# A change to a kernel

A Trainium2 kernel in raw Bass for eight cores. Each change is traced through the code before it is run; then its result is given, and at the end why.

## The inputs

From the reference program:

~~~python
kernel_name = 'mk_prb_d1_jaxref_2048_3200f4'
def setup_inputs(seed: int = 0):
    np.random.seed(seed)
    _w = jnp.asarray
    def _L0_attn_setup():
        import jax, jax.numpy as jnp
        import numpy as np
        D = 2048
        key = jax.random.key(seed)
        ks = jax.random.split(key, 5)
        scale = 1.0 / np.sqrt(D)
        x = jax.random.normal(ks[0], (4, 4096, D), dtype=jnp.float32)
        Wq = jax.random.normal(ks[1], (D, D), dtype=jnp.float32) * scale
        Wk = jax.random.normal(ks[2], (D, D), dtype=jnp.float32) * scale
        Wv = jax.random.normal(ks[3], (D, D), dtype=jnp.float32) * scale
        Wo = jax.random.normal(ks[4], (D, D), dtype=jnp.float32) * scale
        return {'x': x, 'Wq': Wq, 'Wk': Wk, 'Wv': Wv, 'Wo': Wo}
    _L0_attn_in = _L0_attn_setup()
    def _L0_ffn_setup():
        import jax, jax.numpy as jnp
        import numpy as np
        EPS = 1e-08
        def _quantize(w):
            gamma = jnp.mean(jnp.abs(w))
            return jnp.clip(jnp.round(w / (gamma + EPS)), -1.0, 1.0)
        def _bitlinear(x, w):
            return jnp.matmul(x, _quantize(w).T)
        key = jax.random.key(seed)
        k1, k2, k3, k4 = jax.random.split(key, 4)
        d, h = (2048, 5632)
        x = jax.random.normal(k1, (4, 2048, d), dtype=jnp.float32)
        w1 = jax.random.normal(k2, (h, d), dtype=jnp.float32)
        w2 = jax.random.normal(k3, (h, d), dtype=jnp.float32)
        w3 = jax.random.normal(k4, (d, h), dtype=jnp.float32)
        return {'x': x, 'w1': w1, 'w2': w2, 'w3': w3}
    _L0_ffn_in = _L0_ffn_setup()
    _d = {
        "L0_attn_x": _L0_attn_in["x"],
        "L0_attn_Wq": _L0_attn_in["Wq"],
        "L0_attn_Wk": _L0_attn_in["Wk"],
        "L0_attn_Wv": _L0_attn_in["Wv"],
        "L0_attn_Wo": _L0_attn_in["Wo"],
        "L0_ffn_w1": _L0_ffn_in["w1"],
        "L0_ffn_w2": _L0_ffn_in["w2"],
        "L0_ffn_w3": _L0_ffn_in["w3"],
    }
    _x0 = _d["L0_attn_x"]
    _d["L0_attn_x"] = jax.random.normal(jax.random.fold_in(jax.random.key(seed), 1), (4, 8192, 2048), dtype=_x0.dtype)
    del _x0
    return _d
~~~

## The kernel

This version passes the check below. Parts that the changes do not touch are left out, as marked.

~~~python
import numpy as np
import ml_dtypes
from contextlib import ExitStack
import concourse.bass as bass
import concourse.mybir as mybir
from concourse.bass_utils import run_bass_kernel_spmd
F32 = mybir.dt.float32
BF16 = mybir.dt.bfloat16
F16 = mybir.dt.float16
FP8 = mybir.dt.float8e4
AF = mybir.ActivationFunctionType
ALU = mybir.AluOpType
AX = mybir.AxisListType.X
D = 2048
HH = 5632
NB = 4
SEQ = 8192
T = 4096
G = 4
GT = 1024
NSUB = 8
EC = 16
HC = 44
NP = HC // 2
NT = T // 128
FG = 8
FT = 512
DENOM = float(np.float32(np.sqrt(np.float32(2048.0))) / np.float32(8192.0))
N_EL = float(HH * D)
GRAM = [(i, c) for i in range(EC - 1, -1, -1) for c in range(i // 4 + 1)]
PASSES = len(GRAM) // 8
PROD = [(0, 0, 0), (1, 5, 5), (2, 4, 4), (3, 2, 1), (0, 1, 2), (2, 6, 3), (3, 3, 6)]
STOP = (1, 4, 5, 6)
SIDE = [("cast", w, b) for w in (2, 1, 0) for b in range(EC)]
# ... lines 35 to 44 left out
S_HALF = len(SIDE)
SIDE += [("cast", 3, b) for b in range(EC // 2, EC)] + [("tern", 2, b) for b in range(NP, HC)]
NS = len(SIDE)
POS_Z, POS_A, POS_F, POS_O = 4, 20, 20 + 3 * G * EC, 20 + 3 * G * EC + 3 * NP
POS_END = POS_O + 7
A_FIN = 22
J_FIN = 4
def side_until(pos):
# ... lines 53 to 56 left out
    if pos < POS_F:
# ... lines 58 to 60 left out
        return S_ABS12 + -(-(S_T12 - S_ABS12) * (a - 3 * A_FIN - 3) // (3 * (G * EC - 1 - A_FIN)))
    if pos < POS_O:
        j = pos - POS_F + 1
        if j <= 3 * J_FIN + 3:
            return min(S_ABS3, S_T12 + -(-(S_ABS3 - S_T12) * j // (3 * J_FIN)))
        return S_ABS3 + -(-(S_HALF - S_ABS3) * (j - 3 * J_FIN - 3) // (3 * (NP - 1 - J_FIN)))
    return S_HALF + -(-(NS - S_HALF) * (pos - POS_O + 1) // 7)
def side_at(pos):
    return range(side_until(pos - 1) if pos else 0, side_until(pos))
def is_act(j):
    return SIDE[j][0] != "tern"
ACT_NO = [sum(is_act(i) for i in range(j)) for j in range(NS + 1)]
CAST_NO = [sum(SIDE[i][0] == "cast" for i in range(j)) for j in range(NS + 1)]
TERN_NO = [sum(SIDE[i][0] == "tern" for i in range(j)) for j in range(NS + 1)]
N12 = 2 * NP
WO_E = [(0, 3), (3, 6), (6, 9), (9, 12), (12, 14), (14, 16)]
O_UNITS = [("w3", k, u) for k in range(4) for u in range(2)] + [("wo", k, 0) for k in range(6)]
O_UNITS += [("w3", k, u) for k in range(4, 7) for u in range(2)]
NO = len(O_UNITS)
UPG = N12 + 2 * NO
WT = 4
O_END = {0: 2, 1: 4, 2: 6, 3: 8, "wo": 14, 4: 16, 5: 18, 6: 20}
J_A, J_F = side_until(POS_A - 1) + 3, side_until(POS_F - 1) - 3
SLOT, SLOT_NO, SLOT_PREV = [], [], []
for j in range(NS):
    free = [s for s in range(4 if J_A <= j < J_F else 3)]
    used = {s: max([i for i in range(j) if SLOT[i] == s], default=-1) for s in free}
    s = min(free, key=lambda k: used[k])
    SLOT_NO.append(SLOT.count(s) + 1)
    SLOT.append(s)
    SLOT_PREV.append(used[s])
def build_nc():
    nc = bass.Bass("TRN2", target_bir_lowering=False)
    xin = nc.dram_tensor("xin", [T, D], F32, kind="ExternalInput").ap()
    xprev = nc.dram_tensor("xprev", [T, D], F32, kind="ExternalInput").ap()
    wq_b = nc.dram_tensor("wq_b", [EC, 128, D], F32, kind="ExternalInput").ap()
    wk_b = nc.dram_tensor("wk_b", [EC, 128, D], F32, kind="ExternalInput").ap()
    wk_n = nc.dram_tensor("wk_n", [EC, 128, D], F32, kind="ExternalInput").ap()
    wv_b = nc.dram_tensor("wv_b", [EC, 128, D], F32, kind="ExternalInput").ap()
    wo_b = nc.dram_tensor("wo_b", [EC, 128, D], F32, kind="ExternalInput").ap()
    w1_b = nc.dram_tensor("w1_b", [HC, 128, D], F32, kind="ExternalInput").ap()
    w2_b = nc.dram_tensor("w2_b", [HC, 128, D], F32, kind="ExternalInput").ap()
    w3_b = nc.dram_tensor("w3_b", [HC, 128, D], F32, kind="ExternalInput").ap()
    eye_bi = nc.dram_tensor("eye_bi", [128, 128], BF16, kind="ExternalInput").ap()
    out = nc.dram_tensor("out", [T, D], F32, kind="ExternalOutput").ap()
    s_wqkv = nc.dram_tensor("s_wqkv", [3, EC, 128, D], BF16, kind="Internal").ap()
    s_wo = nc.dram_tensor("s_wo", [2, 128, EC * 1024], BF16, kind="Internal").ap()
    s_w12 = nc.dram_tensor("s_w12", [NP, 2, 128, 7 * 1024], FP8, kind="Internal").ap()
    s_w3 = nc.dram_tensor("s_w3", [2, 7, 2, 128, 11 * 512], FP8, kind="Internal").ap()
    s_xnT = nc.dram_tensor("s_xnT", [G, 128, EC * GT], F16, kind="Internal").ap()
    s_vh = nc.dram_tensor("s_vh", [G, 128, EC * GT], BF16, kind="Internal").ap()
    cast_src = [wq_b, wk_b, wv_b, wo_b]
    tern_src = [w1_b, w2_b, w3_b]
    MAP = 16512
    K = 1024
    def at(name, cols, dt, off):
        return nc.alloc_sbuf_tensor_at(name, [128, cols], dt, offset=MAP + off)
    sr = [at(f"sr{i}", D, F32, (169 * K + i * 8 * K) if i < 3 else 160 * K) for i in range(4)]
    slow = at("slow", D, FP8, 193 * K)
    sco = [at(f"sco{i}", D, BF16, 195 * K + i * 4 * K) for i in range(2)]
    sto = [at(f"sto{i}", 7 * 1024, FP8, 100 * K + i * 7 * K) for i in range(2)]
    sto3 = [at(f"sto3{i}", 7 * 512, FP8, 56 * K + i * 3584) for i in range(2)]
    xn = [at(f"xn{n}", D, F16, n * 4 * K) for n in range(NT)]
    gl_off = [sum(k // 4 + 1 for k in range(i)) * 512 for i in range(EC + 1)]
    gl = at("gl", gl_off[EC], BF16, 128 * K)
    gu_off = [sum(3 - k // 4 for k in range(i)) * 512 for i in range(EC + 1)]
    gu = at("gu", gu_off[EC], BF16, 64 * K)
    wvr = [at(f"wvr{i}", D, BF16, 88 * K + i * 4 * K) for i in range(3)]
    wkn = [at(f"wkn{i}", D, F32, 100 * K + i * 8 * K) for i in range(2)]
    xp = [at(f"xp{i}", D, F32, 128 * K + i * 8 * K) for i in range(5)] + sr[:3]
    xf = [at(f"xf{i}", D, F32, i * 8 * K) for i in range(3)]
    xt = [at(f"xt{i}", D, F16, 24 * K + i * 4 * K) for i in range(2)]
    sones = at("sones", GT, BF16, 203 * K)
    xnT = [at("xnT0", EC * GT, F16, 32 * K), at("xnT1", EC * GT, F16, 128 * K)]
    wr = [at(f"wr{i}", D, BF16, (116 * K + i * 4 * K) if i < 3 else (88 * K + (i - 3) * 4 * K))
          for i in range(6)]
    qb = [at(f"qb{i}", GT, BF16, 64 * K + i * 2 * K) for i in range(2)]
    kb = [at(f"kb{i}", GT, BF16, 68 * K + i * 2 * K) for i in range(2)]
    kvb = at("kvb", GT, F32, 72 * K)
    kvt = at("kvt", GT, F32, 76 * K)
    vhr = [at(f"vhr{i}", GT, BF16, 80 * K + i * 2 * K) for i in range(3)]
    X = at("X", 7 * 2048, F16, 0)
    wt = [at(f"wt{i}", 7 * 1024, FP8, 28 * K + i * 7 * K) for i in range(WT)]
    wtb = [at(f"wtb{i}", 3 * 1024, BF16, 28 * K + i * 7 * K) for i in range(WT)]
    HS = NP * 256
# ... lines 146 to 156 left out
    S = 205 * K
# ... lines 158 to 163 left out
    tall = at("tall", 4, F32, S + 1664)
    tneg = at("tneg", 4, F32, S + 1696)
    epst = at("epst", 1, F32, S + 1728)
    stats = [at(f"stats{i}", 24, F32, S + 1760 + i * 96) for i in range(2)]
# ... lines 168 to 171 left out
    def hs(place, j):
        t, p = (hidA, place) if place < 4 else (hidB, place - 4)
        return t[:, p * HS + j * 256:p * HS + (j + 1) * 256]
    def f2t(r, i):
        return (s1[0], s5[0], u2[0], s7[0]) if i == 0 else ob[r > 0]
    with ExitStack() as ctx:
        e = ctx.enter_context
        psA = e(nc.psum_tensor("psA", [128, 2048], F32))
        psB = e(nc.psum_tensor("psB", [128, 2048], F32))
        psX = [psA, psB]
        def bank(b):
            return psX[b // 4][:, (b % 4) * 512:(b % 4 + 1) * 512]
        def sem(name):
            return e(nc.semaphore(name))
        def sems(name, n):
            return [sem(f"{name}{i}") for i in range(n)]
        eye_ld = sem("eye_ld")
        xp_ld, xm_ld = sems("xp_ld", 8), sems("xm_ld", 3)
        wv_ld, wkn_ld = sems("wv_ld", 3), sems("wkn_ld", 2)
        sd_ld, sc_st = sems("sd_ld", 4), sems("sc_st", 2)
        st_st, st3_st = sems("st_st", 2), sems("st3_st", 2)
        wr_ld = sems("wr_ld", 6)
        xnT_st, vh_st = sems("xnT_st", 2), sems("vh_st", 3)
        X_ld, vhat_ld = sem("X_ld"), sem("vhat_ld")
        wt_ld, xr_ld, out_st = sems("wt_ld", WT), sems("xr_ld", 8), sems("out_st", 8)
        consts = sem("consts")
        ln_stat, ln_aggr, ln_rec, ln_nb = sem("ln_stat"), sem("ln_aggr"), sem("ln_rec"), sem("ln_nb")
        gram_evD, mir_evD = sem("gram_evD"), sem("mir_evD")
        z_ev, carry0 = sem("z_ev"), sem("carry0")
        t_low, side_d, t_sum = sem("t_low"), sem("side_d"), sem("t_sum")
        fin_sum, fin_t = sem("fin_sum"), sem("fin_t")
        kv_mul, kv_scan, kv_car, vh = sem("kv_mul"), sem("kv_scan"), sem("kv_car"), sem("vh")
        x_sum = sem("x_sum")
        f_u2, f_v22, f_c22, f_c12, f_c21 = [sem(n) for n in ("f_u2", "f_v22", "f_c22", "f_c12", "f_c21")]
        hid11, hid_w, h_sum = sem("hid11"), sem("hid_w"), sem("h_sum")
        o_u2, o_u7, o_v22, o_x = sem("o_u2"), sem("o_u7"), sem("o_v22"), sem("o_x")
        out_sum = sem("out_sum")
        ln_std, ln_norm = sem("ln_std"), sem("ln_norm")
        side_a = sem("side_a")
        gram_evA, mir_evA, tp_ev = sem("gram_evA"), sem("mir_evA"), sem("tp_ev")
        q_cp, k_cp = sem("q_cp"), sem("k_cp")
        f_s1, f_s5, f_s7, f_sg11, f_sg = sem("f_s1"), sem("f_s5"), sem("f_s7"), sem("f_sg11"), sem("f_sg")
        o_s1, o_s5 = sem("o_s1"), sem("o_s5")
        gram_mm, mir_mm, z_mm, tp_mm = sem("gram_mm"), sem("mir_mm"), sem("z_mm"), sem("tp_mm")
        w_mm, fin_mm, f_mm, o_mm = sem("w_mm"), sem("fin_mm"), sem("f_mm"), sem("o_mm")
        def unit_used(q, n):
            g, k = n // UPG, n % UPG
            if k < N12:
                q.wait_ge(f_mm, 7 * (g * NP + k // 2 + 1))
            else:
                q.wait_ge(o_mm, g * 2 * NO + k - N12 + 1)
        def side_done(q, j):
            if is_act(j):
                q.wait_ge(side_a, ACT_NO[j] + 1)
            else:
                q.wait_ge(side_d, TERN_NO[j] + 1)
        def cast_stored(q, k):
            q.wait_ge(sc_st[k % 2], 16 * (k // 2 + 1))
        def casts_stored(q, k):
            cast_stored(q, k)
            cast_stored(q, k - 1)
        def sync_program(q):
            def x_load(n):
                if n >= 3:
                    q.wait_ge(ln_norm, NT + n - 2)
                q.dma_start(out=xf[n % 3][:], in_=xin[n * 128:(n + 1) * 128, :]).then_inc(xm_ld[n % 3], 16)
            def wv_load(ec):
                cast_stored(q, ec)
                if ec >= 3:
                    q.wait_ge(z_mm, 4 * (ec - 2))
                q.dma_start(out=wvr[ec % 3][:], in_=s_wqkv[2, ec]).then_inc(wv_ld[ec % 3], 16)
            def wkn_load(ec):
                if ec >= 2:
                    q.wait_ge(z_ev, 4 * (ec - 1))
                q.dma_start(out=wkn[ec % 2][:], in_=wk_n[ec]).then_inc(wkn_ld[ec % 2], 16)
            def w_load(a, pi):
                ec, i = a % EC, 3 * a + pi
                if i >= 6:
                    q.wait_ge(w_mm, i - 5)
                elif i >= 3:
                    q.wait_ge(z_mm, 4 * EC)
                if a < EC:
                    if pi == 0:
                        cast_stored(q, 2 * EC + ec)
                    elif pi == 1:
                        cast_stored(q, EC + ec)
                q.dma_start(out=wr[i % 6][:], in_=s_wqkv[pi, ec]).then_inc(wr_ld[i % 6], 16)
            def vh_store(a):
                q.wait_ge(vh, a + 1)
                q.dma_start(out=s_vh[a // EC][:, (a % EC) * GT:(a % EC + 1) * GT],
                            in_=vhr[a % 3][:]).then_inc(vh_st[a % 3], 16)
            def X_load(g):
                src = s_xnT[g // 2].rearrange("p (d t) -> p d t", d=EC)
                for place in range(4):
                    dh, th = place // 2, place % 2
                    t0 = (g % 2) * FT + th * 256
                    q.dma_start(out=X[:, place * 2048:(place + 1) * 2048].rearrange("p (d t) -> p d t", d=8),
                                in_=src[:, 8 * dh:8 * dh + 8, t0:t0 + 256]).then_inc(X_ld, 16)
            def vhat_load(g):
                q.dma_start(out=vhat[:].rearrange("p (e t) -> p e t", e=EC),
                            in_=s_vh[g // 2].rearrange("p (e t) -> p e t", e=EC)[:, :, (g % 2) * FT:(g % 2 + 1) * FT]
                            ).then_inc(vhat_ld, 16)
            def xr_load(r):
                g, p = r // 2, r % 2
                for i in range(2):
                    for b in range(4):
                        row = g * FT + (b // 2) * 256 + i * 128
                        col = p * 1024 + (b % 2) * 512
                        if r:
                            q.wait_ge(out_st[4 * i + b], 16 * r)
                        q.dma_start(out=xr[r > 0][i][b][:], in_=xin[row:row + 128, col:col + 512]
                                    ).then_inc(xr_ld[4 * i + b], 16)
# ... lines 284 to 328 left out
            for a in range(G * EC):
                v = EC + a
                if a % EC == 0:
                    g = a // EC
                    q.wait_ge(tp_ev, 2 * NSUB * (g + 1))
                    for i in range(4):
                        q.dma_start(out=s_xnT[g][:, i * 4 * GT:(i + 1) * 4 * GT],
                                    in_=xnT[g % 2][:, i * 4 * GT:(i + 1) * 4 * GT]).then_inc(xnT_st[g % 2], 16)
                if a + 1 < G * EC:
                    for pi in range(3):
# ... lines 339 to 352 left out
            for g in range(FG):
                for n in range(g * UPG + (0 if g else WT), g * UPG + N12):
                    unit_load(n)
                for p in range(2):
# ... lines 357 to 359 left out
                    if p == 0:
# ... lines 361 to 364 left out
                        vhat_load(g)
                    if g == 0 and p == 1:
                        side_done(q, NS - 1)
                        q.wait_ge(side_a, ACT_NO[NS])
                    xr_load(2 * g + p)
                    for n in range(n0 + 4, n0 + 8):
                        unit_load(n)
                    if p == 1 and g + 1 < FG:
                        if g == 0:
                            q.wait_ge(xnT_st[1], 2 * 64)
# ... lines 375 to 377 left out
        def tensor_program(q):
            def gram_mms(p, u, n):
                i, c = GRAM[8 * p + u]
                w = 512 if c < i // 4 else (i % 4 + 1) * 128
                return q.matmul(bank(u)[:, 0:w], xn[n][:, i * 128:(i + 1) * 128],
                                xn[n][:, c * 512:c * 512 + w], start=(n == 0), stop=(n == NT - 1))
            def transposes(v):
                n, h = v // 2, v % 2
                q.wait_ge(ln_norm, NT + n + 1)
                if v:
                    q.wait_ge(tp_ev, v)
                for k in range(8):
                    c = 8 * h + k
                    ins = q.matmul(psB[:, 1024 + k * 128:1152 + k * 128], xt[n % 2][:, c * 128:(c + 1) * 128],
                                   eyeB[:], start=True, stop=True)
                ins.then_inc(tp_mm, 1)
            def project(ps, off, w, x):
                for d in range(16):
                    for h in range(2):
                        ins = q.matmul(ps[:, off + h * 512:off + (h + 1) * 512],
                                       w[:, d * 128:(d + 1) * 128],
                                       x[:, d * GT + h * 512:d * GT + (h + 1) * 512],
                                       start=(d == 0), stop=(d == 15))
                return ins
            q.wait_ge(eye_ld, 16)
            q.wait_ge(consts, 3)
            for p in range(PASSES):
                for n in range(NT - 4):
                    if p == 0:
                        q.wait_ge(ln_norm, n + 1)
                    for u in range(8):
                        if p and n == 0:
                            q.wait_ge((gram_evA, gram_evD)[u % 2], 4 * (p - 1) + u // 2 + 1)
                        gram_mms(p, u, n)
                if p == 0:
# ... lines 413 to 443 left out
            for a in range(G * EC):
# ... lines 445 to 468 left out
                if a == A_FIN:
                    q.wait_ge(fin_t, 2)
            for g in range(FG):
                last = (g + 1) * NP
                q.wait_ge(x_sum, 4 * (g + 1))
                for j in range(NP):
# ... lines 475 to 495 left out
                    for k, (b, pa, pb) in enumerate(PROD):
# ... lines 497 to 506 left out
                        elif k == 3:
# ... lines 508 to 511 left out
                            if n == J_FIN:
                                q.wait_ge(fin_t, 4)
                        elif k == 4:
                            q.wait_ge(f_s1, n + 1)
# ... lines 516 to 528 left out
                for p in range(2):
                    r = 2 * g + p
                    for o, (what, k, u) in enumerate(O_UNITS):
# ... lines 532 to 565 left out
                        else:
                            e0, e1 = WO_E[k]
                            if k == 0 and p == 0:
                                q.wait_ge(vhat_ld, 16 * (g + 1))
                            for b in (0, 2, 1, 3):
# ... lines 571 to 580 left out
                                for ee in range(e0, e1):
                                    for i in range(2):
                                        t0 = ee * FT + th * 256 + i * 128
                                        w0 = (ee - e0) * 1024 + c * 512
                                        ins = q.matmul(bank(4 * i + b), vhat[:, t0:t0 + 128],
                                                       wtb[n % WT][:, w0:w0 + 512],
                                                       start=(b == 1 and ee == 0),
                                                       stop=(b == 1 and ee == EC - 1),
                                                       skip_group_check=True)
                        ins.then_inc(o_mm, 1)
        def vector_program(q):
            def ln_stats(n):
                i = n - NT
                src = xp[n % 8] if n < NT else xf[i % 3]
                if n < NT:
                    q.wait_ge(xp_ld[n % 8], 16 * (n // 8 + 1))
                else:
                    q.wait_ge(xm_ld[i % 3], 16 * (i // 3 + 1))
                if n >= 2:
                    q.wait_ge(ln_aggr, n - 1)
                for j in range(4):
                    q.bn_stats(stats[n % 2][:, j * 6:(j + 1) * 6],
                               src[:, j * 512:(j + 1) * 512]).then_inc(ln_stat, 1)
                q.wait_ge(ln_stat, 4 * (n + 1))
                if n >= 2:
                    q.wait_ge(ln_nb, n - 1)
                    q.wait_ge(ln_std, n - 1)
                q.bn_aggr(mv[n % 2][:], stats[n % 2][:]).then_inc(ln_aggr, 1)
            def ln_scale(n):
                q.wait_ge(ln_std, n + 1)
                if n >= 2:
                    q.wait_ge(ln_norm, n - 1)
                q.reciprocal(rs[n % 2][:], sd[n % 2][:]).then_inc(ln_rec, 1)
                q.wait_ge(ln_rec, n + 1)
                q.tensor_scalar(nb[n % 2][:], mv[n % 2][:, 0:1], rs[n % 2][:], -1.0,
                                ALU.mult, ALU.mult).then_inc(ln_nb, 1)
            def ternary(j):
                _, m, b = SIDE[j]
                d = TERN_NO[j]
                q.wait_ge(sd_ld[SLOT[j]], 16 * SLOT_NO[j])
                if d == 0:
                    q.wait_ge(fin_t, 2)
                    q.wait_ge(z_ev, 4 * EC)
                if m == 2 and b == 0:
                    q.wait_ge(fin_t, 4)
                    q.wait_ge(w_mm, 3 * 3 * EC)
                    q.wait_ge(xnT_st[0], 2 * 64)
                if d:
                    q.wait_ge(side_d, d)
                q.tensor_scalar(slow[:], sr[SLOT[j]][:], tneg[:, m:m + 1], None, ALU.is_lt,
                                saturate=False).then_inc(t_low, 1)
                q.wait_ge(t_low, d + 1)
                if m < 2:
                    tile = 2 * (b // 2) + m
                    w = sto[tile % 2]
                    dst = w[:, (b % 2) * 2048:(b % 2 + 1) * 2048]
                    if b % 2 == 0 and tile >= 2:
                        q.wait_ge(st_st[tile % 2], 16 * (tile // 2))
                else:
                    tile = N12 + b
                    w = sto3[b % 2]
                    dst = w[:, 0:2048]
                    if b >= 2:
                        q.wait_ge(st3_st[b % 2], 16 * (b // 2))
                q.scalar_tensor_tensor(dst, sr[SLOT[j]][:], tall[:, m:m + 1], slow[:],
                                       ALU.is_gt, ALU.subtract, saturate=False).then_inc(side_d, 1)
                if m < 2 and b % 2 == 0:
                    return
                q.wait_ge(side_d, d + 1)
                s = [w[:, k * len_:(k + 1) * len_] for len_ in (1024 if m < 2 else 512,) for k in range(7)]
                if m < 2:
                    q.tensor_tensor(s[4], s[2], s[3], ALU.add, saturate=False).then_inc(t_sum, 1)
                    q.wait_ge(t_sum, 4 * tile + 1)
                    q.tensor_tensor(s[5], s[4], s[0], ALU.subtract, saturate=False).then_inc(t_sum, 1)
                    q.tensor_tensor(s[2], s[0], s[2], ALU.subtract, saturate=False).then_inc(t_sum, 1)
                    q.wait_ge(t_sum, 4 * tile + 2)
                    q.tensor_tensor(s[6], s[1], s[5], ALU.subtract, saturate=False).then_inc(t_sum, 1)
                else:
                    q.tensor_tensor(s[4], s[1], s[0], ALU.subtract, saturate=False).then_inc(t_sum, 1)
                    q.wait_ge(t_sum, 4 * tile + 1)
                    q.tensor_tensor(s[5], s[3], s[4], ALU.subtract, saturate=False).then_inc(t_sum, 1)
                    q.tensor_tensor(s[1], s[3], s[1], ALU.subtract, saturate=False).then_inc(t_sum, 1)
                    q.wait_ge(t_sum, 4 * tile + 2)
                    q.tensor_tensor(s[6], s[2], s[5], ALU.subtract, saturate=False).then_inc(t_sum, 1)
            def side(pos):
                for j in side_at(pos):
                    if not is_act(j):
                        ternary(j)
            def thresholds(m0, m1, src):
                q.tensor_scalar(tall[:, m0:m1], src, 0.5 / N_EL, 0.5e-8, ALU.mult,
                                ALU.add).then_inc(fin_t, 1)
                q.wait_ge(fin_t, 1 if m0 == 0 else 3)
                q.tensor_scalar(tneg[:, m0:m1], tall[:, m0:m1], -1.0, None, ALU.mult).then_inc(fin_t, 1)
            def X_sums(g):
                s = [X[:, k * 2048:(k + 1) * 2048] for k in range(7)]
                q.wait_ge(X_ld, 64 * (g + 1))
                q.tensor_tensor(s[4], s[1], s[0], ALU.subtract).then_inc(x_sum, 1)
                q.wait_ge(x_sum, 4 * g + 1)
                q.tensor_tensor(s[5], s[3], s[4], ALU.subtract).then_inc(x_sum, 1)
                q.tensor_tensor(s[1], s[3], s[1], ALU.subtract).then_inc(x_sum, 1)
                q.wait_ge(x_sum, 4 * g + 2)
                q.tensor_tensor(s[6], s[2], s[5], ALU.subtract).then_inc(x_sum, 1)
# ... lines 683 to 691 left out
                q.wait_ge(h_sum, 4 * n + 1)
                q.tensor_tensor(hs(5, j), hs(4, j), hs(0, j), ALU.subtract).then_inc(h_sum, 1)
                q.tensor_tensor(hs(2, j), hs(0, j), hs(2, j), ALU.subtract).then_inc(h_sum, 1)
                q.wait_ge(h_sum, 4 * n + 2)
                q.tensor_tensor(hs(6, j), hs(1, j), hs(5, j), ALU.subtract).then_inc(h_sum, 1)
            def two(ap):
                return ap.rearrange("p (m t) -> p m t", m=2)
            q.memset(onesF[:], 1.0).then_inc(consts, 1)
            q.memset(epst[:], 1e-5).then_inc(consts, 1)
            q.memset(sones[:], 1.0).then_inc(consts, 1)
            for n in range(NT):
                ln_stats(n)
                if n:
                    ln_scale(n - 1)
            ln_scale(NT - 1)
            for p in range(PASSES):
                for u in range(1, 8, 2):
                    i, c = GRAM[8 * p + u]
                    w = 512 if c < i // 4 else (i % 4 + 1) * 128
# ... lines 711 to 722 left out
            ln_stats(NT)
            ln_scale(NT)
            for ec in range(EC):
                if ec % 2:
                    ln_stats(NT + (ec + 1) // 2)
                    ln_scale(NT + (ec + 1) // 2)
                q.wait_ge(wkn_ld[ec % 2], 16 * (ec // 2 + 1))
                for c in range(4):
                    z = 4 * ec + c
                    q.wait_ge(z_mm, z + 1)
                    q.scalar_tensor_tensor(wkn[ec % 2][:, c * 512:(c + 1) * 512], bank(z % 6), 1.0,
                                           wkn[ec % 2][:, c * 512:(c + 1) * 512], ALU.mult, ALU.mult,
                                           accum_out=kvs[:, z:z + 1]).then_inc(z_ev, 1)
            q.wait_ge(z_ev, 4 * EC)
            q.tensor_reduce(carry[:], kvs[:].rearrange("p (e c) -> p e c", c=4), AX, ALU.add).then_inc(carry0, 1)
            for a in range(G * EC):
                v, ec = EC + a, a % EC
                if a == A_FIN:
                    q.wait_ge(side_a, ACT_NO[S_ABS12])
                    q.tensor_reduce(pgs[:, 0:2], pg[:, 0:2 * HC].rearrange("p (m h) -> p m h", m=2), AX,
                                    ALU.add).then_inc(fin_sum, 1)
                ln = v % 2 and (v + 1) // 2 < NT
                if ln:
                    ln_stats(NT + (v + 1) // 2)
                for k in range(3):
                    side(POS_A + 3 * a + k)
                if ln:
                    ln_scale(NT + (v + 1) // 2)
                if a == A_FIN:
                    q.wait_ge(fin_mm, 1)
                    thresholds(0, 2, psA[:, 0:2])
                if a == 3 * EC + 6:
                    X_sums(0)
                q.wait_ge(w_mm, 3 * a + 3)
                q.wait_ge(k_cp, a + 1)
                if a:
                    q.wait_ge(kv_scan, a)
# ... lines 760 to 764 left out
                else:
                    q.wait_ge(carry0, 1)
                q.tensor_tensor_scan(kvt[:], sones[:], kvb[:], carry[:, ec:ec + 1],
                                     ALU.mult, ALU.add).then_inc(kv_scan, 1)
                q.wait_ge(kv_scan, a + 1)
                q.tensor_copy(carry[:, ec:ec + 1], kvt[:, GT - 1:GT]).then_inc(kv_car, 1)
                q.wait_ge(q_cp, a + 1)
                if a >= 3:
# ... lines 773 to 778 left out
            q.wait_ge(kv_car, G * EC)
            q.wait_ge(side_a, ACT_NO[J_F])
            for g in range(FG):
                for j in range(NP):
                    n = g * NP + j
                    h = n % 2
                    if n == J_FIN:
                        q.wait_ge(side_a, ACT_NO[S_ABS3])
                        q.tensor_reduce(pgs[:, 2:3], pg[:, 2 * HC:3 * HC], AX, ALU.add).then_inc(fin_sum, 1)
                        q.wait_ge(fin_mm, 2)
# ... lines 789 to 813 left out
                    if g == 0:
                        for k in range(3):
                            side(POS_F + 3 * j + k)
                hidden_rest(g * NP + NP - 1)
                for p in range(2):
                    r = 2 * g + p
                    x = xr[r > 0]
                    if r == 1:
                        q.wait_ge(side_d, TERN_NO[NS])
                        q.wait_ge(side_a, ACT_NO[NS])
                    q.wait_ge(o_mm, NO * r + O_END[1])
                    for i in range(2):
                        t = f2t(r, i)
                        q.wait_ge(o_s1, 2 * r + i + 1)
                        q.tensor_tensor(t[2][:], bank(4 * i + 1), t[0][:], ALU.add).then_inc(o_u2, 1)
                    for i in range(2):
                        t = f2t(r, i)
                        q.wait_ge(o_u2, 2 * r + i + 1)
                        for b in (1, 2):
                            q.wait_ge(xr_ld[4 * i + b], 16 * (r + 1))
# ... lines 834 to 840 left out
                        q.wait_ge(o_s5, 2 * r + i + 1)
                        q.wait_ge(o_u7, 2 * r + i + 1)
                        q.tensor_tensor(t[3][:], t[3][:], t[1][:], ALU.add).then_inc(o_v22, 1)
                    for i in range(2):
                        t = f2t(r, i)
                        q.wait_ge(o_v22, 2 * r + i + 1)
                        q.wait_ge(xr_ld[4 * i + 3], 16 * (r + 1))
                        q.tensor_tensor(x[i][3][:], x[i][3][:], t[3][:], ALU.add).then_inc(o_x, 1)
                    if r == 0:
                        for k in range(4):
                            side(POS_O + k)
                    q.wait_ge(o_x, 6 * (r + 1))
                    for what, b, bk in (("wo", 3, 1), (4, 0, 0), (5, 1, 2), (6, 2, 3)):
                        q.wait_ge(o_mm, NO * r + O_END[what])
                        for i in range(2):
                            q.wait_ge(xr_ld[4 * i + b], 16 * (r + 1))
                            q.tensor_tensor(x[i][b][:], bank(4 * i + bk), x[i][b][:], ALU.add).then_inc(out_sum, 1)
                        if r == 0 and what != 6:
                            side(POS_O + {"wo": 4, 4: 5, 5: 6}[what])
                        if p == 1 and what == 5 and g + 1 < FG:
                            X_sums(g + 1)
        def scalar_program(q):
            def ln_root(n):
                q.wait_ge(ln_aggr, n + 1)
                if n >= 2:
                    q.wait_ge(ln_rec, n - 1)
                q.activation(sd[n % 2][:], mv[n % 2][:, 1:2], AF.Sqrt, bias=epst[:]).then_inc(ln_std, 1)
            def ln_apply(n):
                i = n - NT
# ... lines 870 to 872 left out
                else:
                    dst, src = xt[n % 2], xf[i % 3]
                    if i < 2:
                        q.wait_ge(gram_mm, 8 * PASSES)
                    else:
                        q.wait_ge(tp_mm, 2 * i - 2)
                q.activation(dst[:], src[:], AF.Identity, bias=nb[n % 2][:],
                             scale=rs[n % 2][:]).then_inc(ln_norm, 1)
            def side(pos):
                for j in side_at(pos):
                    what, m, b = SIDE[j]
                    if what == "tern":
                        continue
                    q.wait_ge(sd_ld[SLOT[j]], 16 * SLOT_NO[j])
                    if what == "cast":
                        k = CAST_NO[j]
                        if k >= 2:
                            q.wait_ge(sc_st[k % 2], 16 * (k // 2))
                        q.copy(sco[k % 2][:], sr[SLOT[j]][:]).then_inc(side_a, 1)
                    else:
                        q.activation(sr[SLOT[j]][:], sr[SLOT[j]][:], AF.Abs,
                                     accum_out=pg[:, m * HC + b:m * HC + b + 1]).then_inc(side_a, 1)
            def tp_evict(v):
                n, h = v // 2, v % 2
                g = n // NSUB
                q.wait_ge(tp_mm, v + 1)
                if g >= 2 and n % NSUB == 0 and h == 0:
                    q.wait_ge(xnT_st[g % 2], 64 * (g // 2))
                q.copy(xnT[g % 2][:].rearrange("p (c s) -> p c s", c=EC)[:, 8 * h:8 * h + 8,
                                                                         (n % NSUB) * 128:(n % NSUB + 1) * 128],
                       psB[:, 1024:2048].rearrange("p (c s) -> p c s", c=8)).then_inc(tp_ev, 1)
            def sigmoid_rest(n):
                q.wait_ge(f_c22, n + 1)
                q.wait_ge(f_c12, n + 1)
                q.wait_ge(f_c21, n + 1)
                if n:
                    q.wait_ge(hid_w, n)
                q.activation(sg[:], cc[:, 0:768], AF.Sigmoid).then_inc(f_sg, 1)
            q.wait_ge(consts, 3)
            for n in range(NT):
                ln_root(n)
                if n:
                    ln_apply(n - 1)
            ln_apply(NT - 1)
            for p in range(PASSES):
                if p:
                    side(p - 1)
                for u in range(0, 8, 2):
                    i, c = GRAM[8 * p + u]
# ... lines 922 to 935 left out
            for ec in range(EC):
                if ec % 2:
                    ln_root(NT + (ec + 1) // 2)
                side(POS_Z + ec)
                tp_evict(ec)
                if ec % 2:
                    ln_apply(NT + (ec + 1) // 2)
            for a in range(G * EC):
                v = EC + a
                ln = v % 2 and (v + 1) // 2 < NT
                if ln:
                    ln_root(NT + (v + 1) // 2)
                side(POS_A + 3 * a)
                q.wait_ge(w_mm, 3 * a + 1)
                if a >= 2:
                    q.wait_ge(vh, a - 1)
                q.activation(qb[a % 2][:], psA[:, 0:1024], AF.Copy, scale=DENOM).then_inc(q_cp, 1)
                side(POS_A + 3 * a + 1)
                q.wait_ge(w_mm, 3 * a + 2)
                if a >= 2:
                    q.wait_ge(kv_mul, a - 1)
                q.copy(kb[a % 2][:], psA[:, 1024:2048]).then_inc(k_cp, 1)
                if v < 2 * NT:
                    tp_evict(v)
                if ln:
                    ln_apply(NT + (v + 1) // 2)
                side(POS_A + 3 * a + 2)
            for g in range(FG):
                for j in range(NP):
                    n = g * NP + j
                    h = n % 2
                    q.wait_ge(f_mm, 7 * n + 1)
                    if n >= 2:
                        q.wait_ge(f_u2, n - 1)
                    elif n == 0:
                        q.wait_ge(side_d, TERN_NO[J_F])
                    if g and j < 2:
                        q.wait_ge(o_u2, 4 * g)
                    q.copy(s1[h][:], bank(4 * h)).then_inc(f_s1, 1)
                    if g == 0:
                        side(POS_F + 3 * j)
                    q.wait_ge(f_mm, 7 * n + 3)
                    if n >= 2:
                        q.wait_ge(f_v22, n - 1)
                    if g and j < 2:
                        q.wait_ge(o_x, 12 * g)
                    q.copy(s5[h][:], bank(4 * h + 2)).then_inc(f_s5, 1)
                    if j:
                        sigmoid_rest(n - 1)
                    q.wait_ge(f_mm, 7 * n + 4)
                    if n >= 2:
                        q.wait_ge(f_c22, n - 1)
                    q.copy(s7[h][:], bank(4 * h + 3)).then_inc(f_s7, 1)
                    if g == 0:
                        side(POS_F + 3 * j + 1)
                    q.wait_ge(f_mm, 7 * n + 5)
                    if n >= 2:
                        q.wait_ge(hid11, n - 1)
                    q.activation(sg11[h][:], bank(4 * h)[:, 0:256], AF.Sigmoid).then_inc(f_sg11, 1)
                    if g == 0:
                        side(POS_F + 3 * j + 2)
                sigmoid_rest(g * NP + NP - 1)
                for p in range(2):
                    r = 2 * g + p
                    if r == 0:
                        for k in range(7):
                            side(POS_O + k)
                    if r == 1:
                        q.wait_ge(side_d, TERN_NO[NS])
                    q.wait_ge(o_mm, NO * r + O_END[0])
                    for i in range(2):
                        if p:
                            q.wait_ge(o_u2, 2 * r - 1 + i)
                        elif i == 0:
                            q.wait_ge(f_u2, (g + 1) * NP)
                        elif r:
                            q.wait_ge(o_u2, 2 * r)
                        q.copy(f2t(r, i)[0][:], bank(4 * i)).then_inc(o_s1, 1)
                    q.wait_ge(o_mm, NO * r + O_END[2])
                    for i in range(2):
                        if p:
                            q.wait_ge(o_v22, 2 * r - 1 + i)
                        elif i == 0:
                            q.wait_ge(f_c22, (g + 1) * NP)
                        elif r:
                            q.wait_ge(o_v22, 2 * r)
                        q.copy(f2t(r, i)[1][:], bank(4 * i + 2)).then_inc(o_s5, 1)
                    for k, b in enumerate((3, 0, 1, 2)):
                        for i in range(2):
                            row = g * FT + (b // 2) * 256 + i * 128
                            col = p * 1024 + (b % 2) * 512
                            q.wait_ge(out_sum, 8 * r + 2 * k + i + 1)
                            q.dma_start(out=out[row:row + 128, col:col + 512],
                                        in_=xr[r > 0][i][b][:]).then_inc(out_st[4 * i + b], 16)
            for sl in range(8):
                q.wait_ge(out_st[sl], 16 * 2 * FG)
        def gpsimd_program(q):
            def sd_load(j):
                what, m, b = SIDE[j]
                if j < 3:
                    q.wait_ge(ln_norm, NT - 2 + j)
                elif SLOT_PREV[j] < 0:
                    q.wait_ge(z_mm, 4 * EC)
                else:
                    side_done(q, SLOT_PREV[j])
                src = cast_src[m][b] if what == "cast" else tern_src[m][b]
                q.dma_start(out=sr[SLOT[j]][:], in_=src).then_inc(sd_ld[SLOT[j]], 16)
            def loads_behind(j):
                nonlocal loaded
                while loaded < NS and SLOT_PREV[loaded] <= j:
                    sd_load(loaded)
                    loaded += 1
# ... lines 1048 to 1050 left out
            for j in range(NS):
# ... lines 1052 to 1054 left out
                if what == "cast":
                    k = CAST_NO[j]
                    side_done(q, j)
                    dst = s_wqkv[m, b] if m < 3 else s_wo[b // 8][:, (b % 8) * 2048:(b % 8 + 1) * 2048]
                    q.dma_start(out=dst, in_=sco[k % 2][:]).then_inc(sc_st[k % 2], 16)
                    loads_behind(j)
                elif what == "tern" and m < 2 and b % 2:
                    tile = 2 * (b // 2) + m
                    q.wait_ge(t_sum, 4 * (tile + 1))
                    q.dma_start(out=s_w12[b // 2, m], in_=sto[tile % 2][:]).then_inc(st_st[tile % 2], 16)
                elif what == "tern" and m == 2:
                    p, jj = b // NP, b % NP
                    q.wait_ge(t_sum, 4 * (N12 + b + 1))
                    q.dma_start(out=s_w3[p, :, jj // 11, :, (jj % 11) * 512:(jj % 11 + 1) * 512].rearrange("s p n -> p s n"),
                                in_=sto3[b % 2][:].rearrange("p (s n) -> p s n", s=7)).then_inc(st3_st[b % 2], 16)
        with nc.Block() as block:
            @block.sync
            def _(q):
                sync_program(q)
            @block.tensor
            def _(q):
                tensor_program(q)
            @block.vector
            def _(q):
                vector_program(q)
            @block.scalar
            def _(q):
                scalar_program(q)
            @block.gpsimd
            def _(q):
                gpsimd_program(q)
    return nc
_NC_CACHE = [None]
# ... lines 1088 to 1097 left out
    def blk_sq(W):
        return np.ascontiguousarray(
            W.reshape(16, 128, 16, 128).transpose(0, 3, 2, 1).reshape(16, 128, 2048))
    def blk_out(W, R):
        return np.ascontiguousarray(
            W.reshape(2, 1024, R, 2, 128).transpose(0, 2, 4, 3, 1).reshape(2 * R, 128, 2048))
    def blk_h(W, R):
        return np.ascontiguousarray(
            W.reshape(R, 128, 16, 128).transpose(0, 3, 2, 1).reshape(R, 128, 2048))
# ... lines 1107 to 1135 left out
~~~

## The check

Each version is built for the chip and then run in the instruction-level simulator with its race detector on. The run must end, and the outputs must be finite and agree with the reference within bounds. A version can fail by a data race, a semaphore race, a deadlock, NaN or inf, wrong values, a read of memory that it has not written, or a refusal by the build. The simulator fills memory that was never written with NaN and refuses most reads of bytes that still belong to an earlier tile.

## Change 1, to the kernel above

~~~diff
--- before.py
+++ after.py
@@ -116,8 +116,8 @@
     def at(name, cols, dt, off):
         return nc.alloc_sbuf_tensor_at(name, [128, cols], dt, offset=MAP + off)
     sr = [at(f"sr{i}", D, F32, (169 * K + i * 8 * K) if i < 3 else 160 * K) for i in range(4)]
-    slow = at("slow", D, FP8, 193 * K)
-    sco = [at(f"sco{i}", D, BF16, 195 * K + i * 4 * K) for i in range(2)]
+    slow = at("slow", D, BF16, 193 * K)
+    sco = [at(f"sco{i}", D, BF16, 197 * K + i * 4 * K) for i in range(2)]
     sto = [at(f"sto{i}", 7 * 1024, FP8, 100 * K + i * 7 * K) for i in range(2)]
     sto3 = [at(f"sto3{i}", 7 * 512, FP8, 56 * K + i * 3584) for i in range(2)]
     xn = [at(f"xn{n}", D, F16, n * 4 * K) for n in range(NT)]
@@ -130,7 +130,7 @@
     xp = [at(f"xp{i}", D, F32, 128 * K + i * 8 * K) for i in range(5)] + sr[:3]
     xf = [at(f"xf{i}", D, F32, i * 8 * K) for i in range(3)]
     xt = [at(f"xt{i}", D, F16, 24 * K + i * 4 * K) for i in range(2)]
-    sones = at("sones", GT, BF16, 203 * K)
+    sones = at("sones", GT, BF16, 86 * K)
     xnT = [at("xnT0", EC * GT, F16, 32 * K), at("xnT1", EC * GT, F16, 128 * K)]
     wr = [at(f"wr{i}", D, BF16, (116 * K + i * 4 * K) if i < 3 else (88 * K + (i - 3) * 4 * K))
           for i in range(6)]
@@ -198,7 +198,7 @@
         ln_stat, ln_aggr, ln_rec, ln_nb = sem("ln_stat"), sem("ln_aggr"), sem("ln_rec"), sem("ln_nb")
         gram_evD, mir_evD = sem("gram_evD"), sem("mir_evD")
         z_ev, carry0 = sem("z_ev"), sem("carry0")
-        t_low, side_d, t_sum = sem("t_low"), sem("side_d"), sem("t_sum")
+        side_d, t_sum = sem("side_d"), sem("t_sum")
         fin_sum, fin_t = sem("fin_sum"), sem("fin_t")
         kv_mul, kv_scan, kv_car, vh = sem("kv_mul"), sem("kv_scan"), sem("kv_car"), sem("vh")
         x_sum = sem("x_sum")
@@ -207,7 +207,7 @@
         o_u2, o_u7, o_v22, o_x = sem("o_u2"), sem("o_u7"), sem("o_v22"), sem("o_x")
         out_sum = sem("out_sum")
         ln_std, ln_norm = sem("ln_std"), sem("ln_norm")
-        side_a = sem("side_a")
+        side_a, t_below, t_low = sem("side_a"), sem("t_below"), sem("t_low")
         gram_evA, mir_evA, tp_ev = sem("gram_evA"), sem("mir_evA"), sem("tp_ev")
         q_cp, k_cp = sem("q_cp"), sem("k_cp")
         f_s1, f_s5, f_s7, f_sg11, f_sg = sem("f_s1"), sem("f_s5"), sem("f_s7"), sem("f_sg11"), sem("f_sg")
@@ -400,7 +400,7 @@
                                        start=(d == 0), stop=(d == 15))
                 return ins
             q.wait_ge(eye_ld, 16)
-            q.wait_ge(consts, 3)
+            q.wait_ge(consts, 2)
             for p in range(PASSES):
                 for n in range(NT - 4):
                     if p == 0:
@@ -625,10 +625,6 @@
                     q.wait_ge(fin_t, 4)
                     q.wait_ge(w_mm, 3 * 3 * EC)
                     q.wait_ge(xnT_st[0], 2 * 64)
-                if d:
-                    q.wait_ge(side_d, d)
-                q.tensor_scalar(slow[:], sr[SLOT[j]][:], tneg[:, m:m + 1], None, ALU.is_lt,
-                                saturate=False).then_inc(t_low, 1)
                 q.wait_ge(t_low, d + 1)
                 if m < 2:
                     tile = 2 * (b // 2) + m
@@ -698,7 +694,6 @@
                 return ap.rearrange("p (m t) -> p m t", m=2)
             q.memset(onesF[:], 1.0).then_inc(consts, 1)
             q.memset(epst[:], 1e-5).then_inc(consts, 1)
-            q.memset(sones[:], 1.0).then_inc(consts, 1)
             for n in range(NT):
                 ln_stats(n)
                 if n:
@@ -734,6 +729,8 @@
                                            wkn[ec % 2][:, c * 512:(c + 1) * 512], ALU.mult, ALU.mult,
                                            accum_out=kvs[:, z:z + 1]).then_inc(z_ev, 1)
             q.wait_ge(z_ev, 4 * EC)
+            q.memset(sones[:], 1.0).then_inc(consts, 1)
+            q.wait_ge(consts, 3)
             q.tensor_reduce(carry[:], kvs[:].rearrange("p (e c) -> p e c", c=4), AX, ALU.add).then_inc(carry0, 1)
             for a in range(G * EC):
                 v, ec = EC + a, a % EC
@@ -821,6 +818,9 @@
                     if r == 1:
                         q.wait_ge(side_d, TERN_NO[NS])
                         q.wait_ge(side_a, ACT_NO[NS])
+                    if r == 0:
+                        side(POS_O)
+                        side(POS_O + 1)
                     q.wait_ge(o_mm, NO * r + O_END[1])
                     for i in range(2):
                         t = f2t(r, i)
@@ -847,8 +847,8 @@
                         q.wait_ge(xr_ld[4 * i + 3], 16 * (r + 1))
                         q.tensor_tensor(x[i][3][:], x[i][3][:], t[3][:], ALU.add).then_inc(o_x, 1)
                     if r == 0:
-                        for k in range(4):
-                            side(POS_O + k)
+                        side(POS_O + 2)
+                        side(POS_O + 3)
                     q.wait_ge(o_x, 6 * (r + 1))
                     for what, b, bk in (("wo", 3, 1), (4, 0, 0), (5, 1, 2), (6, 2, 3)):
                         q.wait_ge(o_mm, NO * r + O_END[what])
@@ -881,9 +881,17 @@
             def side(pos):
                 for j in side_at(pos):
                     what, m, b = SIDE[j]
+                    q.wait_ge(sd_ld[SLOT[j]], 16 * SLOT_NO[j])
                     if what == "tern":
+                        d = TERN_NO[j]
+                        q.wait_ge(fin_t, 2 if m < 2 else 4)
+                        if d:
+                            q.wait_ge(side_d, d)
+                        q.activation(slow[:], sr[SLOT[j]][:], AF.Relu, bias=tneg[:, m:m + 1],
+                                     scale=-1.0).then_inc(t_below, 1)
+                        q.wait_ge(t_below, d + 1)
+                        q.activation(slow[:], slow[:], AF.Sign).then_inc(t_low, 1)
                         continue
-                    q.wait_ge(sd_ld[SLOT[j]], 16 * SLOT_NO[j])
                     if what == "cast":
                         k = CAST_NO[j]
                         if k >= 2:
@@ -908,7 +916,7 @@
                 if n:
                     q.wait_ge(hid_w, n)
                 q.activation(sg[:], cc[:, 0:768], AF.Sigmoid).then_inc(f_sg, 1)
-            q.wait_ge(consts, 3)
+            q.wait_ge(consts, 2)
             for n in range(NT):
                 ln_root(n)
                 if n:
@@ -972,8 +980,6 @@
                     if g and j < 2:
                         q.wait_ge(o_u2, 4 * g)
                     q.copy(s1[h][:], bank(4 * h)).then_inc(f_s1, 1)
-                    if g == 0:
-                        side(POS_F + 3 * j)
                     q.wait_ge(f_mm, 7 * n + 3)
                     if n >= 2:
                         q.wait_ge(f_v22, n - 1)
@@ -986,20 +992,19 @@
                     if n >= 2:
                         q.wait_ge(f_c22, n - 1)
                     q.copy(s7[h][:], bank(4 * h + 3)).then_inc(f_s7, 1)
-                    if g == 0:
-                        side(POS_F + 3 * j + 1)
                     q.wait_ge(f_mm, 7 * n + 5)
                     if n >= 2:
                         q.wait_ge(hid11, n - 1)
                     q.activation(sg11[h][:], bank(4 * h)[:, 0:256], AF.Sigmoid).then_inc(f_sg11, 1)
                     if g == 0:
-                        side(POS_F + 3 * j + 2)
+                        for k in range(3):
+                            side(POS_F + 3 * j + k)
                 sigmoid_rest(g * NP + NP - 1)
                 for p in range(2):
                     r = 2 * g + p
                     if r == 0:
-                        for k in range(7):
-                            side(POS_O + k)
+                        side(POS_O)
+                        side(POS_O + 1)
                     if r == 1:
                         q.wait_ge(side_d, TERN_NO[NS])
                     q.wait_ge(o_mm, NO * r + O_END[0])
@@ -1020,7 +1025,12 @@
                         elif r:
                             q.wait_ge(o_v22, 2 * r)
                         q.copy(f2t(r, i)[1][:], bank(4 * i + 2)).then_inc(o_s5, 1)
+                    if r == 0:
+                        side(POS_O + 2)
+                        side(POS_O + 3)
                     for k, b in enumerate((3, 0, 1, 2)):
+                        if r == 0 and k:
+                            side(POS_O + 3 + k)
                         for i in range(2):
                             row = g * FT + (b // 2) * 256 + i * 128
                             col = p * 1024 + (b % 2) * 512
~~~

### Trace

1. Hunks in order.
- `slow` becomes BF16 at 193K, and the `sco` pair moves to 197K.
- `sones` moves from 203K to 86K.
- `t_low` changes owner and `t_below` is new.
- The PE and ACT waits on `consts` drop from 3 to 2.
- `ternary` on DVE loses its `tensor_scalar` into `slow` and the `side_d` wait.
- The `sones` memset moves behind `z_ev` 64, with a DVE wait `consts` 3.
- DVE at r == 0: side positions POS_O and POS_O+1 move ahead of the `o_mm` wait; +2 and +3 stay after `o_x`.
- ACT `side` gains Relu and Sign for "tern" jobs.
- ACT in FFN g == 0: the three side calls move to the end of each j. At r == 0 the seven side calls are spread out.

2. Space. `sr[2]` ends at 169K + 24K = 193K. `slow` is 2048 × 2 bytes, 193K to 197K. `sco` takes 197K to 205K, where `S = 205 * K` starts. `sones` is 1024 × 2 bytes, 86K to 88K; `vhr` ends at 80K + 6K = 86K and `wvr` starts at 88K. No overlap among these printed tiles. The addresses of `hidA`, `vhat`, `xr` and `ob` are left out, so their relation to the moved bytes cannot be formed.

3. `sones` over `gu`. `gu_off[16]` is 4·(3+2+1+0)·512 = 12288 columns, 24 KiB, so `gu` covers 64K to 88K and shares 86K to 88K. Can the memset hit a `gu` still being read? It sits after `q.wait_ge(z_ev, 4 * EC)`; each `z_ev` follows `q.wait_ge(z_mm, z + 1)`, so the z products are finished. `xn[21]` (84K to 88K) belongs to the Gram passes before them. The reader is `tensor_tensor_scan`, behind `q.wait_ge(consts, 3)` on the same engine. That closes the move.

4. `consts`. PE and ACT wait for 2, met by the `onesF` and `epst` memsets. The third increment comes after z work that itself needs PE past its wait, so it cannot stand in for one of the first two. Closed.

5. Arithmetic of the new mask. Relu of `-1.0 * w + tneg` is positive exactly when w < -threshold. Sign maps a positive value to 1 and zero to 0. The Trainium skill's ScalarE page gives `func(scale * in + bias)` with a per-partition bias. BF16 keeps the fp32 exponent range, so a small positive difference does not become zero. `scalar_tensor_tensor` then forms (w > t) - slow as before.

6. Order on `slow`. Relu waits `side_d` d, so the former DVE reader is done. Sign waits `t_below` d+1. DVE waits `t_low` d+1 before reading. `tneg` is behind `fin_t` 2 or 4. The `sr` slot is reloaded after `side_d`, which follows the `t_low` wait and so the Relu read. No race here. New, however, is that DVE now waits on ACT inside `side`, and ACT waits on DVE through `side_d`. The positions in both programs must be compared.

7. Where tern jobs fall. For pos < POS_F past the threshold, `side_until` returns `S_ABS12 + -(-(S_T12 - S_ABS12) * (a - 3 * A_FIN - 3) // (3 * (G * EC - 1 - A_FIN)))`. From the calls `side(POS_A + 3 * a + k)`, the inner count at loop trip a and slot k is 3a + k + 1 (its defining line is left out, but the POS_F branch prints `j = pos - POS_F + 1`). The divisor is 3·41 = 123, the offset 69. The two matrices with m < 2 have 2·44 = 88 ternary blocks; the lines that append them to SIDE are left out, and by its name the range S_ABS12 to S_T12 holds at least these. With 88 jobs: trip 23, k = 0 gives ceil(88/123) = 1; k = 1 gives ceil(176/123) = 2; k = 2 gives ceil(264/123) = 3. So trip 23 has one tern at each of k = 0, 1, 2, with d = 0, 1, 2.

8. Trip a = 23, v = 39. `ln = v % 2 and (v + 1) // 2 < NT`: 39 is odd and 20 < 32, so it is an LN trip, with n = 52.
DVE: `ln_stats(52)`, then `side` for k = 0, 1, 2, and only then `ln_scale(52)`, which writes `rs[0]` and `nb[0]` and increments `ln_nb`.
ACT: `ln_root(52)`, `side` k = 0, q copy, `side` k = 1, k copy, `tp_evict(39)`, `ln_apply(52)`, and only then `side(POS_A + 3 * a + 2)`.

9. Does it stop? k = 0: ACT makes mask d = 0, DVE uses it. k = 1: ACT passes `q_cp` once `w_mm` reaches 70 and makes mask d = 1 after `side_d` 1; DVE consumes it. k = 2: DVE enters `ternary` with d = 2 and stands at `q.wait_ge(t_low, d + 1)`, that is 3. The third `t_low` increment is in ACT's `side` for k = 2, behind `ln_apply(52)`.

10. Can `ln_apply(52)` finish first? Its activation reads `bias=nb[n % 2][:]` and `scale=rs[n % 2][:]`, produced by DVE's `ln_scale(52)`. Its first lines are left out, so the exact wait is unseen. The operands nevertheless need that result: `rs[0]` and `nb[0]` otherwise hold the values of n = 50, and the starting version passed the check with DVE and ACT ordered. `ln_scale(52)` is behind the blocked `ternary` on DVE's queue, which the skill's PSUM page calls strict FIFO. So ACT waits for `ln_nb` from DVE, and DVE waits for `t_low` from ACT: a cycle.

11. Does it hang on one count only? Odd trips 23, 25, ..., 45 all have LN work with the same order. At 88 jobs over 123 slots roughly seven in ten k = 2 slots hold one job, so a slightly different SIDE list still puts a tern there. Before the change, DVE computed the mask itself, so its k = 2 job did not need ACT.

12. Remaining places. In FFN, ACT's sides at the end of j come after `sg11`; DVE's tail of j runs `side` after lines left out. At r == 0 DVE's POS_O and POS_O+1 precede the `o_mm` wait, as on ACT. ACT's POS_O+2 and +3 come after its `o_s5` copies, and its +4 to +6 lie between output stores, each behind `out_sum` of the preceding block. DVE's +4 follows the "wo" sums, so that pairing agrees. These lie after trip 23 and are not reached.

13. Forecast: the mask arithmetic, buffers and semaphore counts hold, but in attention trip 23 DVE's third ternary waits for a mask that ACT makes only after `ln_apply(52)`, which needs `ln_scale(52)` standing behind that ternary. The cycle exists on every schedule; the remaining doubt is the unseen wait lines of `ln_apply` and the unseen SIDE list. A deadlock is expected.

Verdict before the run: it deadlocks (chance of passing: 4 in 100).

### Result

The version deadlocked.

~~~text
DeadlockException: Deadlock detected!
simulate(): machine quiescent with 5 timeline(s) still parked — deadlock:
  Core 0: ACT waits for DVE, DVE waits for ACT.
  Core 0: ACT is stuck at I-50963 (EventSemaphore, just before kernel.py:879): ln_nb (Sem164) is 52 and must be >= 53. DVE I-42646 (TensorScalarPtr, kernel.py:615) would add 1, but comes 6 instructions after I-42640, where DVE is stuck; 11 more instructions would add to it.
  Core 0: DVE is stuck at I-42640 (EventSemaphore, just before kernel.py:641): t_low (Sem195) is 2 and must be >= 3. ACT I-50971 (Activation, kernel.py:893) would add 1, but comes 8 instructions after I-50963, where ACT is stuck; 129 more instructions would add to it.
  Core 0: PE is stuck at I-8167 (EventSemaphore, just before kernel.py:391): ln_norm (Sem192) is 52 and must be >= 53. ACT I-50965 (Activation, kernel.py:879) would add 1, but comes 2 instructions after I-50963, where ACT is stuck; 11 more instructions would add to it.
  Core 0: SP is stuck at I-608 (EventSemaphore, just before kernel.py:261): vh (Sem176) is 23 and must be >= 24. DVE I-42659 (TensorTensor, kernel.py:771) would add 1, but comes 19 instructions after I-42640, where DVE is stuck; 40 more instructions would add to it.
  Core 0: PL is stuck at I-56056 (EventSemaphore, just before kernel.py:1052): side_d (Sem169) is 2 and must be >= 3. DVE I-42641 (TensorScalarPtr, kernel.py:641) would add 1, but comes 1 instruction after I-42640, where DVE is stuck; 129 more instructions would add to it.
~~~

## Trying a fix

Steps 8 to 10 found this cycle. In the message ACT, before `ln_apply(52)`, sees `ln_nb` at 52 of 53; DVE, in its third `ternary`, sees `t_low` at 2 of 3. A repair must order `ln_scale(52)` before DVE's mask waits; its `ln_std` input comes from `ln_root(52)`, ahead of ACT's sides.

~~~diff
--- before.py
+++ after.py
@@ -742,8 +742,7 @@
                 if ln:
                     ln_stats(NT + (v + 1) // 2)
+                    ln_scale(NT + (v + 1) // 2)
                 for k in range(3):
                     side(POS_A + 3 * a + k)
-                if ln:
-                    ln_scale(NT + (v + 1) // 2)
                 if a == A_FIN:
                     q.wait_ge(fin_mm, 1)
~~~

`ln_scale` now needs only `ln_root` of the same trip and older `ln_norm` counts, so ACT's `ln_apply` can finish and reach its third side call in every LN trip. Counts and addresses stay as they were. The new early `ln_std` wait holds DVE before any mask of that trip is needed. The remaining risk is a second fault that the stop at trip 23 hid: FFN order in left-out lines, or the new `sones` and `slow` bytes. A pass is likelier than not. Chance of passing: 82 in 100.

The patched version passed the check.

The run confirms that the cycle is gone and that nothing behind it fails the check; it was not run on a chip. The patch cures the fault and keeps the mask on ACT. It gives up issuing a trip's ternaries before `ln_scale`. The forecast's "needs only" is too narrow: `q.wait_ge(ln_rec, n + 1)` also stands there, on DVE's own reciprocal. Its "A repair must order" is too strict: moving ACT's k = 2 call ahead of `ln_apply` would also break this cycle by the code, though that was not run.

## Why change 1 failed

The deciding rule comes from the code and the message: each queue stops at an unmet wait, so an increment that stands behind such a wait cannot meet the other engine's wait. In the starting kernel the order was harmless, because DVE computed `slow` itself and its ternary needed nothing from ACT's later work. The Trainium skill's page on debugging hangs lists unsatisfiable semaphore waits as a cause, so a chip would hang too.

The trace in hindsight. The forecast was right, and steps 8 to 10 decided it. Step 10 inferred the left-out wait of `ln_apply`; the message confirms that it is on `ln_nb`. Step 7 took 88 jobs for m < 2 from 2 · 44; the message counts 132 masks in all (2 made, 1 blocked, 129 more), which is 3 · 44 and agrees. Of their places it settles only that the third tern blocks in that trip. Step 8's "n = 52" is the call argument 32 + 20, and it holds. Step 12 left the FFN order partly unseen; the patched version ran through it.

To carry over. When work that one engine did alone is split so that a second engine makes an operand, list both engines' issue order around each handover and check that nothing the first issues after its new wait is needed, directly or through another engine, by the second before its new increment.
